# A change to a kernel

A Trainium2 kernel in raw Bass. Each change is traced through the code before it is run; then its result is given, and at the end why.

## The inputs

From the reference program:

~~~python
kernel_name = 'mk_decoder_preln_d1_seqx_r4_4d487b'
~~~

The reference program's inputs, by name, type and shape:

~~~text
x: float32 [8, 256, 256]
ctx_1024: float32 [8, 256, 256]
itok_SxS2_0_2016: int32 [256, 256]
L0_attn_Wq: float32 [256, 256]
L0_attn_Wk: float32 [256, 256]
L0_attn_Wv: float32 [256, 256]
L0_attn_Wo: float32 [256, 256]
L0_attn_gw: float32 [1, 16]
L0_attn_sw: float32 [1, 16]
L0_xattn_igate_w: float32 [8, 768]
L0_xattn_igate_b: float32 [8]
L0_xattn_fgate_w: float32 [8, 768]
L0_xattn_fgate_b: float32 [8]
L0_xattn_rpe: float32 [2017, 256]
L0_xattn_ln_w: float32 [256]
L0_xattn_ln_b: float32 [256]
L0_ffn_rn_g: float32 [256]
L0_ffn_rn_b: float32 [256]
L0_ffn_router_w: float32 [8, 256]
L0_ffn_router_b: float32 [8]
L0_ffn_ln_g: float32 [8, 256]
L0_ffn_ln_b: float32 [8, 256]
L0_ffn_w1: float32 [8, 256, 1024]
L0_ffn_b1: float32 [8, 1024]
L0_ffn_w2: float32 [8, 1024, 256]
L0_ffn_b2: float32 [8, 256]
~~~

## The kernel

This version passes the check below. Parts that the changes do not touch are left out, as marked.

~~~python
from contextlib import ExitStack
import numpy as np
import concourse.bass as bass
from concourse import mybir
from concourse.bass import ds
F32 = mybir.dt.float32
I32 = mybir.dt.int32
ALU = mybir.AluOpType
ACT = mybir.ActivationFunctionType
AX = mybir.AxisListType.X
P = 128
B, S, D = 8, 256, 256
T = B * S // P
HA, DA = 16, 16
HX, DX = 8, 32
E, I = 8, 1024
KC = D // P
HC = HA // KC
XC = HX // KC
# ... lines 20 to 29 left out
NRING = 24
# ... lines 31 to 61 left out
class Chain:
    def __init__(self, eng, sem, base=0):
        self.eng, self.sem, self.n, self.base = eng, sem, 0, base
    def __call__(self, ins):
        self.n += 1
        ins.then_inc(self.sem, 1)
        self.eng.wait_ge(self.sem, self.base + self.n)
def build(nc, x_d, ctx_d, ctxr_d, idx_d, cst_d, wqT_d, wkT_d, wvT_d, woT_d, wk_d, gw_d, sw_d, wg_d, gb_d,
          rpe_d, lnw_d, lnb_d, rng_d, rnb_d, rw_d, rb_d, lg_d, lb_d, w1_d, b1_d, w2_d, b2_d, out_d):
    ctx = ExitStack()
    with ctx:
        phase = ExitStack()
        held = []
        def sem(name):
            h = phase.enter_context(nc.semaphore(name))
            held.append(h)
            return h
# ... lines 79 to 82 left out
        def next_phase():
            with nc.Block() as block:
                @block.sync
                def _(sp):
                    for h in held:
                        sp.sem_clear(h)
            held.clear()
            phase.close()
        def sems(name, n=2):
            return [sem(f"{name}{k}") for k in range(n)]
# ... lines 93 to 100 left out
        hm16 = cst[:, C_HM16:C_HM16 + HC]
        hm32 = cst[:, C_HM32:C_HM32 + XC]
        X = sb("X", [P, T, D])
        QT = sb("QT", [P, KC, B, S])
        KH = sb("KH", [P, (NBLK + 1) * HX * B])
        RING = sb("RING", [P, NRING * D])
# ... lines 107 to 109 left out
        PET = sb("PET", [P, 3, 512])
        GT = sb("GT", [P, 2, 2, HX, B])
        hopi = sb("hopi", [P, NBLK], I32)
        EX = sb("EX", [P, 2, HX * B])
        AT = sb("AT", [P, 2, HX * B])
        psum = [ctx.enter_context(nc.psum_tensor(f"ps{k}", [P, 512], F32)) for k in range(8)]
        slots = sb("slots", [P, 2 * T], I32)
        tile_e = sb("tile_e", [P, NT], I32)
        m_dram = nc.dram_tensor("run_max", [HX * B, S], F32).ap()
        rows_dram = nc.dram_tensor("slot_rows", [NT * P, ROW], F32).ap()
        class Carve:
            def __init__(self, t, size):
                self.t, self.at, self.size = t, 0, size
            def __call__(self, *shape):
                n = int(np.prod(shape))
                a = self.t[:, self.at:self.at + n]
                self.at += n
                assert self.at <= self.size, (self.at, self.size)
                names = [f"d{k}" for k in range(len(shape))]
                if len(shape) == 1:
                    return a
                kw = {k: s for k, s in zip(names, shape)}
                return a.rearrange(f"p ({' '.join(names)}) -> p {' '.join(names)}", **kw)
        def bank(k, *shape):
            n = int(np.prod(shape))
            a = psum[k][:, 0:n]
            if len(shape) == 1:
                return a
            names = [f"d{j}" for j in range(len(shape))]
            return a.rearrange(f"p ({' '.join(names)}) -> p {' '.join(names)}", **dict(zip(names, shape)))
        def passes(eng, step):
            with eng.Fori(0, B // 2 - 1) as i:
                step(i, False)
            step(B // 2 - 1, True)
        cu = Carve(U, U_W)
        ce = Carve(PET[:, :, :].rearrange("p a b -> p (a b)"), 3 * 512)
        wqT, wkT, woT = cu(KC, D), cu(KC, D), cu(KC, D)
        wvx = cu(KC, D + 2 * HA)
        wg6 = cu(6, 2 * HX)
        gbias = cu(2 * HX)
        gwc, swc, swb = cu(1), cu(1), cu(HC)
# ... lines 151 to 156 left out
        v2 = [[cu(HA, 2 * DA), cu(HA, 2 * DA)], [cu(HA, 2 * DA), ce(HA, 2 * DA)]]
        vx = [cu(2, D + 2 * HA) for _ in range(2)]
        am = [cu(2, 4, P) for _ in range(2)]
        sm = [cu(KC, P) for _ in range(2)]
        qblk = [cu(2, HC, P) for _ in range(2)]
# ... lines 162 to 169 left out
        eg = [cu(2, 2 * HA) for _ in range(2)]
        lgg = [cu(2, HA) for _ in range(2)]
        gc = [cu(2, HA) for _ in range(2)]
        coef = [cu(2, HA) for _ in range(2)]
# ... lines 174 to 180 stand in the diff
        mv2_r, rstd2_r, q_r = sems("mv2_r"), sems("rstd2_r"), sems("q_r")
        eg_r, g_r, lg_r, gc_r, vp_r = sems("eg_r"), sems("g_r"), sems("lg_r"), sems("gc_r"), sems("vp_r")
        qb_r, av_d, att_r, cx_r, gct_r, lgx_r = sems("qb_r"), sems("av_d"), sems("att_r"), sems("cx_r"), sems("gct_r"), sems("lgx_r")
        T_full, T_cp, P_full, P_cp = sems("T_full"), sems("T_cp"), sems("P_full"), sems("P_cp")
# ... lines 185 to 188 left out
        def rows_of(n):
            if n < NFIRST or NFIRST + NRING <= n < NPRE + NRING:
                k = n if n < NFIRST else n - NRING
                return KH[:, k * D:(k + 1) * D]
            k = (n - NFIRST if n < NPRE else n - NPRE - NRING) % NRING
            return RING[:, k * D:(k + 1) * D]
# ... lines 195 to 201 left out
        with nc.Block() as block:
            @block.sync
            def _(sp):
                sp.dma_start(hopi[:, :], idx_d).then_inc(ld_idx, 16)
                prime(sp, T_cp, P_cp, S_cp, att_r)
                sp.dma_start(X[:, 0:4], x_d[0:2].rearrange("b (c p) d -> p (b c) d", p=P)).then_inc(ld_x, 16)
                sp.dma_start(cst[:, :], cst_d).then_inc(ld_cst, 16)
                for dst, src in ((wqT, wqT_d), (wkT, wkT_d), (wvx[:, :, 0:D], wvT_d), (woT, woT_d), (wkN, wk_d)):
                    sp.dma_start(dst, src.rearrange("(k p) n -> p k n", p=P)).then_inc(ld_w, 16)
                sp.dma_start(wg6, wg_d.rearrange("(k p) n -> p k n", p=P)).then_inc(ld_w, 16)
# ... lines 212 to 218 stand in the diff
                        sp.sem_inc(sp_on, 1)
                        sp.dma_start(cx[u], ctx_d[ds(2 * i + u, 1)].rearrange("o (c p) d -> p (o c) d", p=P)) \
                            .then_inc(cx_r[u], 16)
            @block.gpsimd
            def _(pool):
                pool.wait_ge(ld_idx, 16)
                for n in range(NPRE + NRING):
                    gather(pool, n)
            @block.tensor
            def _(pe):
                pe.wait_ge(ld_w, 16 * 9)
                pe.wait_ge(ld_cst, 16)
                pe.wait_ge(w_ready, 1)
                for k in range(KC):
                    for o in range(KC):
                        mm = pe.matmul(bank(0, 512)[:, k * HA + o * HC:k * HA + (o + 1) * HC],
                                       wkN[:, o, k * P:(k + 1) * P], swb, start=True, stop=True)
                mm.then_inc(w_full, 1)
                pe.wait_ge(w_ready, 2)
# ... lines 238 to 242 left out
                with pe.Fori(0, B // 2) as i:
# ... lines 244 to 262 left out
                    def cum(u):
                        pe.wait_ge(lg_r[u], i + 1)
                        pe.wait_ge(P_cp[u], PU * i + P_CUM + 1)
                        o = bank(4 * u + 1, 2, HA)
# ... lines 267 to 269 left out
                    def state(u):
# ... lines 271 to 273 left out
                        for j in range(KC):
                            mm = pe.matmul(o[:, j, :], ktok[u][:, j * P:(j + 1) * P],
                                           packed(v2[u][0])[:, j * XC:(j + 1) * XC],
                                           start=True, stop=True)
                        mm.then_inc(P_full[u], 1)
                    def score(u, n):
# ... lines 280 to 284 left out
                        pe.matmul(bank(4 * u + 2, 512), kT[u][:, j, c * P:(c + 1) * P],
                                  qblk[u][:, n // 2 % 2, half:HC:2, :],
                                  start=True, stop=True).then_inc(S_full[u], 1)
                    def values(u, n):
# ... lines 289 to 297 left out
                        for hh in range(4):
                            mm = pe.matmul(o[32 * hh:32 * hh + 32], v2[u][c][:, j * HC + 2 * hh + half, :],
# ... lines 300 to 328 left out
                    def gates(u, part):
# ... lines 330 to 341 left out
                        if part == 1:
# ... lines 343 to 349 left out
                    both(p_tok, wvx, D + 2 * HA, 0, P_V0)
                    both(p_tok, wvx, D + 2 * HA, 1, P_V1)
# ... lines 352 to 366 left out
            def _(act):
                act.preload_act_table_set("natural_log_exp_and_others")
                def rs(i, u, ready, done, link):
                    act.wait_ge(ready[u], i + 1)
                    link(nc.scalar.activation(rstd[u], mv[u][:, :, 1], ACT.Ln, bias=eps_ap[:, 0:1]))
                    nc.scalar.activation(rstd[u], rstd[u], ACT.Exp, scale=-0.5).then_inc(done[u], 1)
# ... lines 373 to 376 left out
                def step(i, last):
                    link = Chain(act, ch_a, HEAD + i * CHAIN)
                    def t_copy(u, dsts, use):
                        act.wait_ge(T_full[u], TU * i + use + 1)
                        for dst in dsts:
                            ins = nc.scalar.activation(dst, bank(4 * u, KC, S), ACT.Copy)
                        ins.then_inc(T_cp[u], 1)
                    def p_copy(u, dst, shape, use):
                        act.wait_ge(P_full[u], PU * i + use + 1)
                        nc.scalar.activation(dst, bank(4 * u + 1, *shape), ACT.Copy).then_inc(P_cp[u], 1)
# ... lines 387 to 392 left out
                    for c in range(2):
                        for u in range(2):
                            p_copy(u, vx[u][:, c, :], (D + 2 * HA,), P_V0 + c)
                    for u in range(2):
                        act.wait_ge(P_cp[u], PU * i + P_V1 + 1 + 1)
                        nc.scalar.activation(eg[u], vx[u][:, :, D:D + 2 * HA], ACT.Exp, scale=-1.0).then_inc(eg_r[u], 1)
# ... lines 399 to 409 left out
                    for u in range(2):
                        act.wait_ge(S_full[u], SU * i + 6)
                        nc.scalar.activation(lgx[u], lgg[u].unsqueeze(3).to_broadcast([P, 2, HA, DA]), ACT.Copy)                             .then_inc(lgx_r[u], 1)
# ... lines 413 to 418 left out
                        rs(i, u, mv2_r, rstd2_r, link)
                    for u in range(2):
                        t_copy(u, [QT[:, :, ds(2 * i + u, 1), :].squeeze(2) if not last else QT[:, :, 2 * i + u, :], qT[u]], T_Q)
                    assert last or link.n == CHAIN
# ... lines 423 to 440 stand in the diff
                pads = [0]
                for u in range(2):
                    for c in range(2):
                        ins = nc.vector.memset(v2[u][c], 0.0)
                def stats(i, u, done, link):
                    t0 = 4 * i + 2 * u
                    spacer()
                    for c in range(2):
                        ins = nc.vector.bn_stats(st[u][:, c, :], X[:, ds(t0 + c, 1)].rearrange("p o d -> p (o d)"))
# ... lines 450 to 454 left out
                def norm(i, u, dst, ready, done):
                    dve.wait_ge(ready[u], i + 1)
                    t0 = 4 * i + 2 * u
                    for c in range(2):
                        ins = nc.vector.tensor_scalar(dst[u][:, c, :], X[:, ds(t0 + c, 1)].rearrange("p o d -> p (o d)"),
                                                      mv[u][:, c, 0:1], rstd[u][:, c:c + 1], ALU.subtract, ALU.mult)
                    ins.then_inc(done[u], 1)
                link = Chain(dve, ch_v, 1)
                dve.wait_ge(ld_x, 16)
                for u in range(2):
# ... lines 465 to 471 stand in the diff
                    def blocks(u, m):
                        c, j = m // 2, m % 2
                        if m == 0:
# ... lines 475 to 477 left out
                        q = qT[u][:, j, c * P:(c + 1) * P].unsqueeze(1).to_broadcast([P, HC, P])
                        nc.vector.tensor_tensor(qblk[u][:, m % 2], q, hm16.unsqueeze(2).to_broadcast([P, HC, P]),
                                                ALU.mult).then_inc(qb_r[u], 1)
# ... lines 481 to 483 left out
                    for u in range(2):
                        dve.wait_ge(eg_r[u], i + 1)
                        link(nc.vector.tensor_scalar(eg[u], eg[u], 1.0, None, ALU.add))
                        link(nc.vector.reciprocal(eg[u], eg[u]))
                        nc.vector.tensor_scalar(coef[u], eg[u][:, :, 0:HA], 1e-6, None, ALU.max).then_inc(g_r[u], 1)
                    def masked(u, n):
# ... lines 490 to 492 left out
                        nc.vector.tensor_tensor(am[u][:, n % 2], bank(4 * u + 2, 4, P),
                                                tri.unsqueeze(1).to_broadcast([P, 4, P]), ALU.mult) \
# ... lines 495 to 497 left out
                    for u in range(2):
                        dve.wait_ge(P_full[u], PU * i + P_CUM + 1)
                        ins = nc.vector.tensor_scalar(gc[u], bank(4 * u + 1, 2, HA), -30.0, 30.0, ALU.max, ALU.min)
                        ins.then_inc(P_cp[u], 1)
                        dve.wait_ge(lg_r[u], i + 1)
                        link(nc.vector.tensor_tensor(coef[u], vx[u][:, :, D + HA:D + 2 * HA], eg[u][:, :, HA:2 * HA],
                                                     ALU.mult))
                    for u in range(2):
                        dve.wait_ge(gc_r[u], i + 1)
                        link(nc.vector.tensor_scalar(gc[u], gc[u], 1e-6, None, ALU.add))
                        link(nc.vector.reciprocal(eg[u][:, :, 0:HA], gc[u]))
                        link(nc.vector.tensor_tensor(coef[u], coef[u], eg[u][:, :, 0:HA], ALU.mult))
                        for c in range(2):
                            ins = nc.vector.tensor_tensor(packed(v2[u][c]),
                                                          vx[u][:, c, 0:D].rearrange("p (a s e) -> p a s e", s=2, e=DA),
                                                          coef[u][:, c, :].rearrange("p (a s) -> p a s", s=2).unsqueeze(3)
                                                          .to_broadcast([P, HA // 2, 2, DA]), ALU.mult)
                        ins.then_inc(vp_r[u], 1)
                    for n in range(1, SU):
# ... lines 517 to 527 left out
                        if n == 1:
                            for u in range(2):
                                dve.wait_ge(P_full[u], PU * i + P_STATE + 1)
                                ins = nc.vector.tensor_tensor(sm[u], bank(4 * u + 1, KC, P),
                                                              blkm.unsqueeze(1).to_broadcast([P, KC, P]), ALU.mult)
# ... lines 533 to 537 left out
                    for u in range(2):
                        dve.wait_ge(gct_r[u], i + 1)
                        dve.wait_ge(av_d[u], SU * i + SU)
                        nc.vector.scalar_tensor_tensor(xnT[u], gcT[u], 1e-6, bank(4 * u + 3, KC, S), ALU.add, ALU.mult) \
                            .then_inc(att_r[u], 1)
                    for u in range(2):
                        dve.wait_ge(P_full[u], PU * i + P_OUT + 1)
                        xt = X[:, ds(4 * i + 2 * u, 2), :]
                        nc.vector.tensor_tensor(xt, bank(4 * u + 1, 2, D), xt, ALU.add).then_inc(P_cp[u], 1)
# ... lines 547 to 551 left out
                    for u in range(2):
                        dve.wait_ge(P_full[u], PU * i + P_GATE + 1)
                        for c in range(2):
                            o = GT[:, c, :, :, ds(2 * i + u, 1)].rearrange("p g h o -> p (g h) o")
                            ins = nc.vector.tensor_tensor(o, bank(4 * u + 1, 2, 2 * HX)[:, c, :].unsqueeze(2),
                                                          gbias.unsqueeze(2), ALU.add)
# ... lines 558 to 564 stand in the diff
        turned, prod = sem("turned"), sem("prod")
        pet_r, kh_cp = sems("pet_r"), sems("kh_cp")
        NPAIR = (NBLK + 1) // 2
        NGRP = (NBLK + GRP - 1) // GRP
# ... lines 569 to 572 left out
            return sum(16 * (min(NBLK, (k + 1) * GRP) - k * GRP) for k in range(g % NGS, g + 1, NGS))
        def turn_copy(copy, wait, q):
            wait(turned, q + 1)
            if q >= 3:
# ... lines 577 to 582 stand in the diff
            n = min(NBLK, (g + 1) * GRP)
            wait(prod, (n + 1) // 2)
            w = (n - g * GRP) * HX * B
            if g >= NMIX:
# ... lines 587 to 593 left out
            for k in range(2):
                n0, n1 = max(1, g * GRP + 4 * k), g * GRP + 4 * k + 4
                w = n1 - n0
                ins = nc.vector.copy_predicated(out[:, 4 * k + 4 - w:4 * k + 4],
                                                tri.bitcast(I32)[:, n0 - 1:n1 - 1].unsqueeze(2).to_broadcast([P, w, HX * B]),
# ... lines 599 to 609 left out
        with nc.Block() as block:
# ... lines 611 to 616 left out
            def _(pool):
                for n in range(NPRE + NRING, NBLK):
                    last = n - NRING if n >= NPRE + 2 * NRING else n - NPRE - NRING + NFIRST
# ... lines 620 to 622 left out
            def _(pe):
# ... lines 624 to 635 left out
                def products(q):
# ... lines 637 to 640 left out
                    pet = PET[:, q % 3, :].rearrange("p (n j m) -> p n j m", n=2, j=KC)
                    for n in tiles(q):
                        for j in range(KC):
                            if g < NMIX:
                                o = mixed(g)[n % GRP // 4].rearrange("p n (j h b) s -> p n j h b s", j=KC, h=XC)[:, n % 4, j]
                                if n == 0:
                                    rhs = QBLK[:, j, :, :, S - 1:S].to_broadcast([P, XC, B, 2])
                                else:
                                    rhs = QBLK[:, j, :, :, n - 1:S - n + 1:S - 2 * n]
                            else:
                                o = bank(4 + 2 * (g % 2), GRP, KC, XC, B)[:, n % GRP, j]
                                rhs = QBLK[:, j, :, :, n - 1]
                            mm = pe.matmul(o, pet[:, n % 2, j, :], rhs, start=True, stop=True, skip_group_check=True)
                    mm.then_inc(prod, 1)
# ... lines 655 to 683 stand in the diff
                for g in range(2):
                    for c in range(2):
                        mm = pe.transpose(bank(0, 2, 2, P)[0:R, g, c, :], GT[:, c, g].rearrange("p h b -> p (h b)"), ident)
                mm.then_inc(r_full, 1)
# ... lines 688 to 693 left out
            def _(act):
# ... lines 695 to 697 left out
                nc.scalar.activation(r_l, r_t, ACT.Exp, scale=-1.0).then_inc(r_ach, 1)
# ... lines 699 to 701 left out
                nc.scalar.activation(EX[:, :, :], bank(2, 2, R), ACT.Exp, scale=-1.0)
            @block.vector
            def _(dve):
# ... lines 705 to 710 left out
                link(nc.vector.tensor_tensor_scan(r_F, r_one, r_t, 0.0, ALU.mult, ALU.add))
                link(nc.vector.tensor_tensor(r_a, ig, r_F, ALU.subtract))
                nc.vector.tensor_tensor_scan(r_M, r_a, r_a, -3.0e38, ALU.max, ALU.max).then_inc(r_nm, 1)
                dve.wait_ge(r_nm, 1)
                nc.vector.tensor_tensor(r_ml, r_F, r_M, ALU.add)
                nc.vector.tensor_copy(r_rev[:, 0:P], r_a[:, S - 1:P - 1:-1]).then_inc(r_am, 1)
                dve.wait_ge(r_tt, 1)
# ... lines 718 to 743 stand in the diff
        h_cp, var_r, mrs_r, hn_r, x2_r = sems("h_cp"), sems("var_r"), sems("mrs_r"), sems("hn_r"), sems("x2_r")
        m_ch, m_ach = sem("m_ch"), sem("m_ach")
        AU, BU = 4, 3
        with nc.Block() as block:
# ... lines 748 to 759 stand in the diff
                        sp.wait_ge(A_full[u], AU * i + 1)
                        sp.sem_inc(sp_on, 1)
                        sp.wait_ge(v1_r[u], i + 1)
                        sp.sem_inc(sp_on, 1)
                        sp.dma_start(mx[u][:, 0].rearrange("p h d -> p (h d)"),
                                     ctx_d[ds(2 * i + u, 1), 0:P].rearrange("o p d -> p (o d)")).then_inc(mx_r[u], 16)
                        sp.dma_start(mx[u][:, 1].rearrange("p h d -> p (h d)"),
                                     ctxr_d[ds(2 * i + u, 1)].rearrange("o p d -> p (o d)")).then_inc(mx_r[u], 16)
                        for j in range(KC):
                            sp.wait_ge(ex_r[j], 2 * i + u + 1)
# ... lines 770 to 779 stand in the diff
                ins.then_inc(m_cst, 1)
                pool.wait_ge(m_cst, 1)
                def mask(i, u, j):
                    pool.wait_ge(ex_r[j], 2 * i + u + 1 + 1)
                    nc.gpsimd.tensor_tensor(Dm[j][:, :, 0:P], Dm[j][:, :, 0:P],
                                            tri.unsqueeze(1).to_broadcast([P, XC, P]), ALU.mult)
                    nc.gpsimd.tensor_tensor(Dm[j][:, :, S:S + P], Dm[j][:, :, S:S + P],
                                            trirev.unsqueeze(1).to_broadcast([P, XC, P]), ALU.mult) \
                        .then_inc(dec_r[j], 1)
                def residual(i, u):
                    pool.wait_ge(hn_r[u], i + 1)
                    h = tmp[u].rearrange("p a b -> p (a b)")[:, 0:2 * D].rearrange("p (c d) -> p c d", c=2)
                    nc.gpsimd.tensor_tensor(h, h, lnwb.unsqueeze(1).to_broadcast([P, 2, D]), ALU.mult).then_inc(x2_r[u], 1)
                    pool.wait_ge(x2_r[u], 3 * i + 1 + 1)
                    nc.gpsimd.tensor_tensor(h, h, lnbb.unsqueeze(1).to_broadcast([P, 2, D]), ALU.add).then_inc(x2_r[u], 1)
                    pool.wait_ge(x2_r[u], 3 * i + 2 + 1)
                    xt = X[:, ds(4 * i + 2 * u, 2), :]
                    nc.gpsimd.tensor_tensor(xt, xt, h, ALU.add).then_inc(x2_r[u], 1)
# ... lines 798 to 809 left out
            def _(pe):
# ... lines 811 to 818 left out
                def score(i, u, m):
# ... lines 820 to 826 left out
                    if q < 2:
                        rhs = QBLK[:, j, 2 * q:2 * q + 2, b, :].rearrange("p h o s -> p h (o s)")
                        lhs = mk[u][:, j, 0:P]
                    else:
                        rhs = QBLK[:, j, :, b, P:S].rearrange("p h o s -> p h (o s)")
                        lhs = mk[u][:, j, P:S]
                    pe.matmul(o, lhs, rhs, start=True, stop=True).then_inc((B_full if m % 2 else A_full)[u], 1)
                def values(i, u, j):
# ... lines 835 to 838 left out
                    for hh in range(XC):
                        h = j * XC + hh
                        for c in range(2):
                            o = bank(4 * u + 2 + c, HX, NVX)[:, h, :]
                            mm = pe.matmul(o, Dm[j][:, hh, c * P:(c + 1) * P], v1[u][:, 0, h, :],
                                           start=True, stop=(c == 0), skip_group_check=True)
                        mm = pe.matmul(o, Dm[j][:, hh, S:S + P], v1[u][:, 1, h, :],
# ... lines 846 to 873 left out
            def _(act):
# ... lines 875 to 878 left out
                def vals(i, u):
                    act.wait_ge(h_cp[u], i + 1)
                    nc.scalar.activation(v1[u][:, :, :, 0:DX], mx[u], ACT.Copy).then_inc(v1_r[u], 1)
                def decay(i, u, j, link):
# ... lines 883 to 891 left out
                    nc.scalar.activation(Dm[j], Dm[j], ACT.Exp, scale=-1.0).then_inc(ex_r[j], 1)
                def rs(i, u, link):
                    act.wait_ge(var_r[u], i + 1)
                    link(nc.scalar.activation(hmu[u], hmu[u], ACT.Ln, bias=eps_ap[:, 0:1], scale=1.0 / DX))
                    nc.scalar.activation(hmu[u], hmu[u], ACT.Exp, scale=-0.5).then_inc(mrs_r[u], 1)
# ... lines 897 to 919 left out
            def _(dve):
                def weights(i, u, m):
# ... lines 922 to 935 left out
                    if q == 2:
                        nc.vector.tensor_tensor(tt[:, :, ::-1], sc[:, :, ::-1], kh, ALU.add).then_inc(cpd, 1)
                    else:
                        nc.vector.tensor_tensor(tt, sc, kh, ALU.add).then_inc(cpd, 1)
# ... lines 940 to 942 left out
                    nc.vector.tensor_tensor(d, tt, d, ALU.mult).then_inc(c_r[j], 1)
                def finish(i, u, link):
# ... lines 945 to 969 left out
                    nc.vector.tensor_reduce(out=hmf, in_=sq, op=ALU.add, axis=AX).then_inc(var_r[u], 1)
                def scale(i, u):
# ... lines 972 to 1023 left out
        f_ld, f_w, f_rb = sem("f_ld"), sem("f_w"), sem("f_rb")
        fmv_r, frs_r, zt_r = sems("fmv_r", FS), sems("frs_r", FS), sems("zt_r", FS)
        FT_full, FT_cp, FL_full, FL_cp = sems("FT_full", FS), sems("FT_cp", FS), sems("FL_full", FS), sems("FL_cp", FS)
        f_ch, f_ach, f_df, f_ex, f_cb = sem("f_ch"), sem("f_ach"), sem("f_df"), sem("f_ex"), sem("f_cb")
        f_ct, f_cc, f_bb, f_pk, f_ps, f_sl = sem("f_ct"), sem("f_cc"), sem("f_bb"), sem("f_pk"), sem("f_ps"), sem("f_sl")
        f_wt, f_sc, f_x, f_st = sem("f_wt"), sem("f_sc"), sem("f_x"), sem("f_st")
        with nc.Block() as block:
            @block.sync
            def _(sp):
# ... lines 1033 to 1041 left out
                sp.dma_start(out_d[0:B * S].rearrange("(t p) d -> p t d", p=P), X[:, :, :]).then_inc(f_st, 16)
                sp.dma_start(out_d[B * S:B * S + P], X[:, 0]).then_inc(f_st, 16)
# ... lines 1044 to 1046 left out
            def _(pool):
                pool.wait_ge(f_sl, 1)
                pool.wait_ge(f_cb, 1)
                for u in range(FS):
                    pool.wait_ge(FT_cp[u], B // FS + 1)
                for k in range(2 * T):
                    pool.indirect_dma_start(out=rows_dram, out_offset=bass.IndirectOffsetOnAxis(ap=slots[:, k:k + 1], axis=0),
                                            in_=ZR[:, k % T, :], in_offset=None).then_inc(f_sc, 16)
                pool.wait_ge(f_sc, 16 * 2 * T)
            @block.tensor
            def _(pe):
# ... lines 1058 to 1079 left out
                pe.matmul(bank(1, T * E), ones, picked.rearrange("p t e -> p (t e)"), start=True, stop=True).then_inc(f_ps, 1)
# ... lines 1081 to 1092 left out
            def _(act):
                with act.Fori(0, B // FS) as i:
                    link = Chain(act, f_ach, FS * i)
                    for u in range(FS):
                        act.wait_ge(fmv_r[u], i + 1)
                        link(nc.scalar.activation(frs[u], fmv[u][:, :, 1], ACT.Ln, scale=1 + LN_EPS, bias=eps_ap[:, 1:2]))
                        nc.scalar.activation(frs[u], frs[u], ACT.Exp, scale=-0.5).then_inc(frs_r[u], 1)
                    for u in range(FS):
                        act.wait_ge(FT_full[u], i + 1)
                        nc.scalar.activation(ZR[:, ds(2 * FS * i + 2 * u, 2), 0:D], hid[u], ACT.Copy)
                        nc.scalar.activation(zs[u], bank(u, KC, S), ACT.Copy).then_inc(FT_cp[u], 1)
# ... lines 1104 to 1110 left out
            def _(dve):
# ... lines 1112 to 1116 left out
                for k in range(KC):
                    nc.vector.tensor_scalar(rnbb[:, k, :], ones, rnbc[:, k:k + 1], None, ALU.mult)
                    ins = nc.vector.tensor_scalar(rwp[:, k, :], rwT[:, k, :], rngc[:, k:k + 1], None, ALU.mult)
                ins.then_inc(f_w, 1)
                dve.wait_ge(f_rb, 1)
                nc.vector.tensor_tensor(rbb, bank(7, E), rbb, ALU.add)
                FCHAIN = FS
                with dve.Fori(0, B // FS) as i:
                    link = Chain(dve, f_ch, FCHAIN * i)
                    def tokens(u, c):
                        return X[:, ds(2 * FS * i + 2 * u + c, 1)].rearrange("p o d -> p (o d)")
# ... lines 1128 to 1136 left out
                    for u in range(FS):
                        dve.wait_ge(frs_r[u], i + 1)
                        dve.wait_ge(FT_cp[u], i + 1)
                        for c in range(2):
                            ins = nc.vector.tensor_scalar(hid[u][:, c, :], tokens(u, c), fmv[u][:, c, 0:1],
                                                          frs[u][:, c:c + 1], ALU.subtract, ALU.mult)
                        ins.then_inc(zt_r[u], 1)
                    for u in range(FS):
                        dve.wait_ge(FL_full[u], i + 1)
                        nc.vector.tensor_tensor(LG[:, ds(2 * FS * i + 2 * u, 2), :], bank(4 + u, 2, E),
                                                rbb.unsqueeze(1).to_broadcast([P, 2, E]), ALU.add).then_inc(FL_cp[u], 1)
                    assert link.n == FCHAIN, link.n
                for u in range(FS):
                    dve.wait_ge(FL_cp[u], B // FS + 1)
                link = Chain(dve, f_ch, FCHAIN * (B // FS))
                iota = cst[:, C_IOTA:C_IOTA + E].unsqueeze(1).to_broadcast([P, T, E])
                def wide(a):
                    return a.unsqueeze(2).to_broadcast([P, T, E])
                src = LG
                for k, m in enumerate((M1, M2)):
                    link(nc.vector.tensor_reduce(out=m, in_=src, op=ALU.max, axis=AX))
                    link(nc.vector.tensor_tensor(EQ, src, wide(m), ALU.is_ge))
                    link(nc.vector.tensor_tensor(EQ, EQ, iota, ALU.mult))
                    link(nc.vector.tensor_reduce(out=IX, in_=EQ, op=ALU.min, axis=AX))
                    link(nc.vector.tensor_tensor(OH[k], iota, wide(IX), ALU.is_equal))
                    if k == 0:
                        link(nc.vector.tensor_scalar(LG2, OH[0], -3.0e38, None, ALU.mult))
                        link(nc.vector.tensor_tensor(LG2, LG2, LG, ALU.add))
                        src = LG2
                nc.vector.tensor_tensor(picked, OH[0], OH[1], ALU.add).then_inc(f_pk, 1)
                nc.vector.tensor_tensor(M2, M2, M1, ALU.subtract).then_inc(f_df, 1)
                dve.wait_ge(f_ps, 1)
                link(nc.vector.tensor_copy(count, bank(1, T, E).rearrange("p t e -> p e t")))
                link(nc.vector.tensor_tensor_scan(upto.rearrange("p e t -> p (e t)"), cst[:, C_RESET:C_RESET + E * T],
                                                  count.rearrange("p e t -> p (e t)"), 0.0, ALU.mult, ALU.add))
                link(nc.vector.tensor_tensor(over, upto[:, :, T - 1:T].to_broadcast([P, E, T]),
                                             cst[:, C_CNT:C_CNT + T].unsqueeze(1).to_broadcast([P, E, T]), ALU.is_gt))
                link(nc.vector.tensor_reduce(out=ntile, in_=over, op=ALU.add, axis=AX))
                link(nc.vector.tensor_tensor_scan(tile_end, ones[:, 0:E], ntile, 0.0, ALU.mult, ALU.add))
                link(nc.vector.tensor_tensor(open_, tile_end.unsqueeze(1).to_broadcast([P, NT, E]),
                                             cst[:, C_TILE:C_TILE + NT].unsqueeze(2).to_broadcast([P, NT, E]), ALU.is_le))
                link(nc.vector.tensor_reduce(out=tile_f, in_=open_, op=ALU.add, axis=AX))
                nc.vector.tensor_scalar(tile_e[:, :], tile_f, float(E - 1), None, ALU.min)
                link(nc.vector.tensor_tensor(base, tile_end, ntile, ALU.subtract))
                link(nc.vector.tensor_scalar(base, base, float(P), -1.0, ALU.mult, ALU.add))
                link(nc.vector.tensor_tensor(upto, upto, count, ALU.subtract))
                link(nc.vector.tensor_tensor(slot_of, upto.rearrange("p e t -> p t e"),
                                             base.unsqueeze(1).to_broadcast([P, T, E]), ALU.add))
                link(nc.vector.tensor_tensor(slot_of, bank(0, T, E), slot_of, ALU.add))
                for k in range(2):
                    link(nc.vector.tensor_tensor(EQ, OH[k], slot_of, ALU.mult))
                    link(nc.vector.tensor_reduce(out=slot_f[:, k * T:(k + 1) * T], in_=EQ, op=ALU.add, axis=AX))
                nc.vector.tensor_copy(slots[:, :], slot_f).then_inc(f_sl, 1)
                dve.wait_ge(f_ex, 1)
                link(nc.vector.tensor_scalar(PR, M2, 1.0, None, ALU.add))
                link(nc.vector.reciprocal(PR, PR))
                link(nc.vector.tensor_tensor(M2, M2, PR, ALU.mult))
                link(nc.vector.tensor_tensor(OH[0], OH[0], wide(PR), ALU.mult))
                link(nc.vector.tensor_tensor(OH[1], OH[1], wide(M2), ALU.mult))
                nc.vector.tensor_tensor(comb, OH[0], OH[1], ALU.add).then_inc(f_cb, 1)
                dve.wait_ge(f_bb, 1)
# ... lines 1198 to 1204 stand in the diff
        meta = [cg(1 + E) for _ in range(2)]
        hT = [cg(KC, P) for _ in range(2)]
        w1c = [QT[:, u].rearrange("p b s -> p (b s)").rearrange("p (k n) -> p k n", k=KC) for u in range(2)]
        gel = [cg(NI, P) for _ in range(2)]
# ... lines 1209 to 1212 left out
        Z_full, h_r, w1_v, w1_a, U_full, gel_r, Y_full, y_r, put = counters = [
            sem(n) for n in ("Z_full", "h_r", "w1_v", "w1_a", "U_full", "gel_r", "Y_full", "y_r", "put")]
        z_ld, meta_ld, scat = sems("z_ld"), sems("meta_ld"), sem("scat")
# ... lines 1216 to 1229 left out
        with nc.Block() as block:
# ... lines 1231 to 1250 left out
            def _(pool):
                def step(n, u, i):
                    pool.wait_ge(y_r, done(n))
                    nc.gpsimd.tensor_tensor(pool_pad[:, 2 * u:2 * u + 1], ones[:, 0:1], ones[:, 1:2], ALU.mult)
                    pool.indirect_dma_start(out=out_d, out_offset=bass.IndirectOffsetOnAxis(ap=tok[:, u:u + 1], axis=0),
                                            in_=ysb[u], in_offset=None, bounds_check=B * S + P - 1, oob_is_err=True,
                                            compute_op=ALU.add).then_inc(scat, 16)
                    pool.wait_ge(scat, 16 * (n + 1))
                    nc.gpsimd.tensor_tensor(pool_pad[:, 2 * u + 1:2 * u + 2], ones[:, 0:1], ones[:, 1:2], ALU.mult) \
# ... lines 1260 to 1319 left out
            def _(dve):
                def weights(n, u, i):
# ... lines 1322 to 1326 left out
                    nc.vector.tensor_scalar(b1c[u], b1s[:, one(e), :].rearrange("p o n -> p (o n)"), 1.0, None,
                                            ALU.mult).then_inc(w1_v, 1)
# ... lines 1329 to 1339 left out
                def step(n, u, i):
# ... lines 1341 to 1348 left out
                    nc.vector.tensor_scalar(ysb[u], bank(7, 2, D)[:, u], meta[u][:, ds(e + 1, 1)], None,
                                            ALU.mult).then_inc(y_r, 1)
# ... lines 1351 to 1377 left out
~~~

## The check

Each version is built for the chip and then run in the instruction-level simulator with its race detector on. The run must end, and the outputs must be finite and agree with the reference within bounds. A version can fail by a data race, a semaphore race, a deadlock, NaN or inf, wrong values, a read of memory that it has not written, or a refusal by the build. The simulator fills memory that was never written with NaN and refuses most reads of bytes that still belong to an earlier tile.

## Change 1, to the kernel above

~~~diff
--- before.py
+++ after.py
@@ -174,7 +174,7 @@
         wkN = qblk[0][:, 0, 0:4, :].rearrange("p a (b c) -> p (a b c)", b=1).rearrange("p (k n) -> p k n", k=KC)
         sp_on = ctx.enter_context(nc.semaphore("sp_on"))
         gat = [ctx.enter_context(nc.semaphore(f"gathered{k}")) for k in range(NGS)]
-        ld_idx, ld_cst, ld_x, ld_w = sem("ld_idx"), sem("ld_cst"), sem("ld_x"), sem("ld_w")
+        ld_idx, ld_cst, ld_x, ld_xr, ld_w = sem("ld_idx"), sem("ld_cst"), sem("ld_x"), sem("ld_xr"), sem("ld_w")
         w_ready, w_full = sem("w_ready"), sem("w_full")
         ch_v, ch_a = sem("ch_v"), sem("ch_a")
         mv_r, rstd_r, xn_r = sems("mv_r"), sems("rstd_r"), sems("xn_r")
@@ -212,7 +212,7 @@
                 sp.dma_start(gbias, gb_d.partition_broadcast(P)).then_inc(ld_w, 16)
                 sp.dma_start(gwc, gw_d).then_inc(ld_w, 16)
                 sp.dma_start(swc, sw_d).then_inc(ld_w, 16)
-                sp.dma_start(X[:, 4:T], x_d[2:B].rearrange("b (c p) d -> p (b c) d", p=P)).then_inc(ld_x, 16)
+                sp.dma_start(X[:, 4:T], x_d[2:B].rearrange("b (c p) d -> p (b c) d", p=P)).then_inc(ld_xr, 16)
                 with sp.Fori(0, B // 2) as i:
                     for u in range(2):
                         sp.wait_ge(T_cp[u], TU * i + 1)
@@ -423,18 +423,9 @@
                 passes(act, step)
             @block.vector
             def _(dve):
-                dve.wait_ge(ld_cst, 16)
-                dve.wait_ge(ld_w, 16 * 9)
                 nc.vector.memset(eps_ap[:, 0:1], LN_EPS)
                 nc.vector.memset(eps_ap[:, 1:2], LN_EPS ** 2)
                 nc.vector.memset(wvx[:, :, D:D + 2 * HA], 0.0).then_inc(ch_v, 1)
-                nc.vector.tensor_scalar(swb, hm16, swc, None, ALU.mult).then_inc(w_ready, 1)
-                nc.vector.tensor_tensor(wg6[:, 2:4, :], wg6[:, 2:4, :], wg6[:, 4:6, :], ALU.add)
-                dve.wait_ge(ch_v, 1)
-                for k in range(KC):
-                    nc.vector.tensor_scalar(wvx[:, k, D + k * HC:D + (k + 1) * HC], hm16, gwc, None, ALU.mult)
-                dve.wait_ge(w_full, 1)
-                nc.vector.tensor_copy(wvx[:, :, D + HA:D + 2 * HA], bank(0, KC, HA)).then_inc(w_ready, 1)
                 def spacer():
                     nc.vector.memset(pad_v[:, pads[0] % 8:pads[0] % 8 + 1], 0.0)
                     pads[0] += 1
@@ -465,7 +456,16 @@
                     stats(0, u, mv_r, link)
                 for u in range(2):
                     norm(0, u, xna, rstd_r, xn_r)
-                dve.wait_ge(ld_x, 32)
+                dve.wait_ge(ld_cst, 16)
+                dve.wait_ge(ld_w, 16 * 9)
+                nc.vector.tensor_scalar(swb, hm16, swc, None, ALU.mult).then_inc(w_ready, 1)
+                nc.vector.tensor_tensor(wg6[:, 2:4, :], wg6[:, 2:4, :], wg6[:, 4:6, :], ALU.add)
+                dve.wait_ge(ch_v, 1)
+                for k in range(KC):
+                    nc.vector.tensor_scalar(wvx[:, k, D + k * HC:D + (k + 1) * HC], hm16, gwc, None, ALU.mult)
+                dve.wait_ge(w_full, 1)
+                nc.vector.tensor_copy(wvx[:, :, D + HA:D + 2 * HA], bank(0, KC, HA)).then_inc(w_ready, 1)
+                dve.wait_ge(ld_xr, 16)
                 HEAD, CHAIN = 3, 16
                 def step(i, last):
                     link = Chain(dve, ch_v, HEAD + i * CHAIN)
@@ -558,7 +558,6 @@
                         ins.then_inc(P_cp[u], 1)
                     assert last or link.n == CHAIN, link.n
                 passes(dve, step)
-        next_phase()
         QBLK = U[:, 0:KC * XC * B * S].rearrange("p (j h b s) -> p j h b s", j=KC, h=XC, b=B)
         KHv = KH[:, :].rearrange("p (s h b) -> p s h b", h=HX, b=B)
         qblk_v, qblk_a, late_cp, filled = sem("qblk_v"), sem("qblk_a"), sem("late_cp"), sem("filled")
@@ -577,6 +576,9 @@
                 wait(prod, q - 2)
             w = len(tiles(q)) * KC * P
             copy(PET[:, q % 3, 0:w], bank(q % 4, 512)[:, 0:w]).then_inc(pet_r[q % 2], 1)
+        QP = P // 2
+        def query_parts(part):
+            return slice(part * QP, (part + 1) * QP), slice(S - (part + 1) * QP, S - part * QP)
         def mixed(g):
             return [bank(4 + 2 * (g % 2) + k, GRP // 2, HX * B, 2) for k in range(2)]
         def group_copy(copy, wait, g):
@@ -655,29 +657,40 @@
                 for q in range(NPAIR + 2):
                     if q < NPAIR:
                         turn(q)
-                    if q == 2:
-                        pe.wait_ge(qblk_v, 1)
-                        pe.wait_ge(qblk_a, 1)
+                    if q >= 2 and (q == 2 or (q - 2) * 2 % QP == 0 and (q - 2) * 2 <= P - QP):
+                        pe.wait_ge(qblk_v, (q - 2) * 2 // QP + 1)
+                        pe.wait_ge(qblk_a, (q - 2) * 2 // QP + 1)
                     if q >= 2:
                         products(q - 2)
             @block.scalar
             def _(act):
-                for h in range(XC):
-                    ins = nc.scalar.activation(QBLK[:, 1, h], QT[:, 1], ACT.Copy, scale=hm32[:, h:h + 1])
-                ins.then_inc(qblk_a, 1)
+                for part in range(P // QP):
+                    for sl in query_parts(part):
+                        for h in range(XC):
+                            ins = nc.scalar.activation(QBLK[:, 1, h, :, sl], QT[:, 1, :, sl], ACT.Copy, scale=hm32[:, h:h + 1])
+                    ins.then_inc(qblk_a, 1)
                 copies(lambda o, a: nc.scalar.activation(o, a, ACT.Copy), act.wait_ge, 0)
             @block.vector
             def _(dve):
-                for h in range(XC):
-                    ins = nc.vector.tensor_scalar(QBLK[:, 0, h], QT[:, 0], hm32[:, h:h + 1], None, ALU.mult)
-                ins.then_inc(qblk_v, 1)
+                for part in range(P // QP):
+                    for sl in query_parts(part):
+                        for h in range(XC):
+                            ins = nc.vector.tensor_scalar(QBLK[:, 0, h, :, sl], QT[:, 0, :, sl], hm32[:, h:h + 1], None,
+                                                          ALU.mult)
+                    ins.then_inc(qblk_v, 1)
                 copies(nc.vector.tensor_copy, dve.wait_ge, 1)
-        next_phase()
         R = HX * B
-        cr = Carve(RING, NRING * D)
+        cr = Carve(RING[:, 4096:], NRING * D - 4096)
         r_t, r_l, r_F, r_a, r_M, r_ml, r_rev, r_one = [cr(S)[0:R] for _ in range(8)]
         r_full, r_ch, r_ab, r_ln, r_nm, r_am = sem("r_full"), sem("r_ch"), sem("r_ab"), sem("r_ln"), sem("r_nm"), sem("r_am")
         r_tt, r_dma, r_ach = sem("r_tt"), sem("r_dma"), sem("r_ach")
+        cp = Carve(PET[:, :, :].rearrange("p a b -> p (a b)"), 3 * 512)
+        v1 = [cp(2, HX, DX + 1) for _ in range(2)]
+        lnwb = cp(D)
+        rwT, rngc, rnbc, rbb = cp(KC, E), cp(KC), cp(KC), cp(E)
+        kept = cp.at - (KC * E + 2 * KC + E)
+        lnbb = QT[:, :, :, :].rearrange("p j b s -> p (j b s)")[:, KC * B * S - D:]
+        m_ld = sem("m_ld")
         with nc.Block() as block:
             @block.tensor
             def _(pe):
@@ -718,26 +731,27 @@
                 nc.vector.tensor_scalar(AT[:, :, :], bank(1, 2, R), -1.0, None, ALU.mult)
             @block.sync
             def _(sp):
+                sp.dma_start(lnwb, lnw_d.partition_broadcast(P)).then_inc(m_ld, 16)
+                sp.dma_start(lnbb, lnb_d.partition_broadcast(P)).then_inc(m_ld, 16)
+                sp.dma_start(rwT, rw_d.rearrange("(k p) n -> p k n", p=P)).then_inc(m_ld, 16)
+                sp.dma_start(rngc, rng_d).then_inc(m_ld, 16)
+                sp.dma_start(rnbc, rnb_d).then_inc(m_ld, 16)
+                sp.dma_start(rbb, rb_d.partition_broadcast(P)).then_inc(m_ld, 16)
+                sp.wait_ge(m_ld, 16 * 6)
                 sp.wait_ge(r_nm, 1)
                 sp.dma_start(m_dram, r_M).then_inc(r_dma, 16)
                 sp.wait_ge(r_dma, 16)
         co = Carve(RING, NRING * D)
         cq = Carve(QT[:, :, :, :].rearrange("p j b s -> p (j b s)"), KC * B * S)
-        cp = Carve(PET[:, :, :].rearrange("p a b -> p (a b)"), 3 * 512)
         NVX = DX + 1
         mx = [co(2, HX, DX) for _ in range(2)]
         mk = [co(KC, S) for _ in range(2)]
         nm = [co(XC, S) for _ in range(2)]
         Dm = [cq(XC, S + P) for _ in range(2)]
         tmp = [co(2, 512) for _ in range(2)]
-        v1 = [cp(2, HX, NVX) for _ in range(2)]
         pst = [cq(2, HX) for _ in range(2)]
         hmu = [cq(2, HX) for _ in range(2)]
-        lnwb = cp(D)
-        rwT, rngc, rnbc, rbb = cp(KC, E), cp(KC), cp(KC), cp(E)
-        kept = cp.at - (KC * E + 2 * KC + E)
-        lnbb = cq(D)
-        m_ld, m_cst, m_par = sem("m_ld"), sem("m_cst"), sem("m_par")
+        m_cst = sem("m_cst")
         mx_r, nm_r, v1_r, mk_r = sems("mx_r"), sems("nm_r"), sems("v1_r"), sems("mk_r")
         A_full, B_full, A_cp, B_cp = sems("A_full"), sems("B_full"), sems("A_cp"), sems("B_cp")
         ex_r, dec_r, c_r, pv_r = sems("ex_r"), sems("dec_r"), sems("c_r"), sems("pv_r")
@@ -748,12 +762,6 @@
             @block.sync
             def _(sp):
                 prime(sp, A_full, v1_r, ex_r, pv_r, h_cp, A_cp, B_cp, x2_r)
-                sp.dma_start(rwT, rw_d.rearrange("(k p) n -> p k n", p=P)).then_inc(m_par, 16)
-                sp.dma_start(rngc, rng_d).then_inc(m_par, 16)
-                sp.dma_start(rnbc, rnb_d).then_inc(m_par, 16)
-                sp.dma_start(rbb, rb_d.partition_broadcast(P)).then_inc(m_par, 16)
-                sp.dma_start(lnwb, lnw_d.partition_broadcast(P)).then_inc(m_ld, 16)
-                sp.dma_start(lnbb, lnb_d.partition_broadcast(P)).then_inc(m_ld, 16)
                 m_v = m_dram.rearrange("(h b) s -> b h s", b=B)
                 with sp.Fori(0, B // 2) as i:
                     for u in range(2):
@@ -770,10 +778,8 @@
                             sp.sem_inc(sp_on, 1)
                             sp.dma_start(nm[j], m_v[ds(2 * i + u, 1), j * XC:(j + 1) * XC].rearrange("o h s -> (o h) s")
                                          .partition_broadcast(P)).then_inc(nm_r[j], 16)
-                sp.wait_ge(m_par, 16 * 4)
             @block.gpsimd
             def _(pool):
-                pool.wait_ge(m_ld, 32)
                 nc.gpsimd.tensor_scalar(lnwb, lnwb, 1.0, None, ALU.add)
                 for u in range(2):
                     ins = nc.gpsimd.memset(v1[u][:, :, :, DX:NVX], 1.0)
@@ -1198,7 +1204,6 @@
                 for t in range(0, T, 2):
                     ins = nc.vector.tensor_tensor(X[:, t:t + 2, :], bank(t // 2, 2, D), X[:, t:t + 2, :], ALU.add)
                 ins.then_inc(f_x, 1)
-        next_phase()
         NI = I // P
         cg = Carve(RING, NRING * D)
         z_in = [cg(D) for _ in range(2)]
~~~

### Trace

1. Hunks in order.
- A new semaphore `ld_xr`; the second X load, into `X[:, 4:T]`, increments it.
- The weight preparation on the vector queue (`swb`, `wg6`, `wvx` columns, bank 0) moves below the first `stats`/`norm`; `ld_x` 32 becomes `ld_xr` 16.
- `next_phase()` goes after phase 1, after the turn/product block and before the expert phase.
- QBLK is written in two column parts, with `qblk_v`/`qblk_a` reaching 2, and PE waits twice.
- `cr` moves to RING from column 4096. `cp` (v1, lnwb, rwT, rngc, rnbc, rbb) is carved earlier, `lnbb` moves to the tail of QT, and six loads move into the row block on `m_ld`; `m_par` goes.

2. X loads. The first load increments `ld_x` by 16, and `dve.wait_ge(ld_x, 16)` precedes `stats(0, u)`, which reads X tiles 0 to 3. Before, two loads shared this semaphore, and the Trainium skill's page on DMA warns that increments of two DMAs in flight can together meet such a wait. Now only one load feeds each semaphore. Tiles 4 to 15 are guarded by `dve.wait_ge(ld_xr, 16)` before the passes. A wait for `ld_x` 32 in an unseen line would hang; none is printed.

3. Chain counts. `memset(wvx...)` raises `ch_v` to 1. `Chain(dve, ch_v, 1)` then waits for 2 and 3, if each `stats` links once as `HEAD = 3` requires. No moved instruction increments `ch_v`, so `HEAD` still fits. The moved `dve.wait_ge(ch_v, 1)` is already met, and the first link's wait for 2 needs the memset's increment as well. So the `wvx` memset is complete before the tensor_scalar writes over it.

4. Could the moved block deadlock? The vector queue runs `stats`, whose `mv_r` lets ACT do `rs(0, ...)`; `norm` waits for `rstd_r`. ACT needs only `eps_ap`, `mv` and `ch_a` there. No printed line makes it wait for PE first. PE sits at `pe.wait_ge(w_ready, 1)`. After `norm`, the vector queue gives `w_ready` 1, PE computes bank 0 and gives `w_full`, and the copy gives `w_ready` 2. The order is acyclic.

5. Do writes now ahead of the loads collide with them? `memset(wvx[:, :, D:D+2*HA])` covers columns 256 to 287 of each 288-wide row; the load writes `wvx[:, :, 0:D]`, columns 0 to 255. The bytes are disjoint. The `v2` memsets touch separate `cu` pieces and PET, neither a load destination. `wkN` lies in `qblk[0]`, and `norm` writes `xna`, whose carve is left out, as are those of `eps_ap` and `pad_v`. Nothing printed places them over `qblk` or `cst`.

6. `eps_ap` on ACT: the memsets precede the `wvx` memset on the strict-FIFO vector queue, and the chain's wait for `ch_v` stands between them and the statistics that raise `mv_r`. ACT's read therefore follows.

7. Removed `next_phase()`. It held a Block with clears, then closed the semaphores. Does anything order the phases now? Each phase is still in its own `with nc.Block()`. The row block and the following block already stood without `next_phase()`, and there `mx` was loaded over RING bytes that held `r_*`, after primed waits only. The clears themselves also depended on the preceding Block having finished. So the Block end carries the order between phases.

8. Are values or names reused? Later phases create fresh names (`qblk_v`, `turned`, `r_full`, `mx_r`, `Z_full`), with no printed duplicate. Count through the fourth part: about 55 in phase 1, 10 for turn/product, 9 for rows, about 38 after that, with `sp_on` and `gat` on top. That is near 120, under the 256 on the core, of which some are reserved. The final two phases hold fewer: 19 printed singles and pairs of f plus 7·FS, then about 14.

9. QBLK parts. QP = 64. Part 0 writes columns 0–63 and 192–255; part 1 writes 64–127 and 128–191. Together they cover all 256. QT slices have the same shape `[P, 8, 64]`, so operands match. Which columns does PE read? For n = 0, column 255. For n ≥ 1, start n−1, step 256−2n: columns n−1 and 255−n. n = 1 reads 0 and 254; n = 63 reads 62 and 192, the last of part 0. n = 64 reads 63 and 191, so it needs part 1.

10. When does PE wait? With p = q−2, the waits fall at p = 0 (value 1) and at p = 32, where 64 % 64 = 0 and 64 ≤ 64 (value 64//64+1 = 2). Products p covers n = 2p and 2p+1, as `pet[:, n % 2]` and `wait(prod, (n + 1) // 2)` imply; `tiles` itself is left out. So p = 31 covers 62 and 63, and p = 32 covers 64 and 65 after the second wait. The pure group reads n−1, later still. p = 64 gives 128 > 64, and no wait for 3 is made. The boundary is exact.

11. Does each increment cover its part? `ins` is the last of eight instructions per part on a FIFO engine, on ACT and on the vector engine alike. Both queues finish both parts before `copies`, so PE's waits are fed without needing the products. PE reading part 0 while part 1 is written shares no byte, though the strided spans interleave.

12. `cr`: 6144 − 4096 = 2048 columns, eight pieces of 256 = 2048; the assert holds. In the next block `mx` 1024, `mk` 1024, `nm` 2048 end at 4096, so `r_*` falls under `tmp`, after the Block end.

13. PET: v1 takes 2·528 = 1056, then lnwb to 1312, then rwT 16, rngc 2, rnbc 2, rbb 8, to 1340 ≤ 1536. Carve order is unchanged, so `kept` is 1312 as before. Are PET's products still being read when the loads begin? PET's readers are in the turn/product block, which has ended; the printed row-block lines use GT, EX, AT and RING, not PET.

14. `lnbb` is QT columns 3840–4095. `Dm` takes 3072, `pst` 32 and `hmu` 32, ending at 3136: disjoint. QT's readers (the QBLK writes) are in the earlier block.

15. Lost waits. `pool.wait_ge(m_ld, 32)` and `m_par` go; `sp.wait_ge(m_ld, 16 * 6)` in the row block counts exactly six loads at their full sum, before that Block ends. So `tensor_scalar(lnwb, ...)` on gpsimd in the next block reads landed bytes. `r_nm` does not depend on SP, so the wait ahead of it cannot cycle.

16. Expert phase: scatter is waited by `f_sc`; the wait for `f_st` lies in left-out lines, but the old clear of `f_st` also needed it to be finished.

17. Weighing: no printed access is left unordered and no count is short. The riskiest new access is PE's read of column 191 at n = 64, closed by the wait for value 2 at q = 34. What remains open is unseen carves of `xna` and `eps_ap`. The forecast is a pass.

Verdict before the run: it passes the check (chance of passing: 84 in 100).

### Result

The version passed the check.

## Why change 1 passed

A near version failed with a semaphore race:

~~~text
SemaphoreRace: SP (I-72) increments semaphore 114:ld_x from 16 to 32 and is not ordered after DVE (I-958)'s wait for it >= 16, which can be met by SP (I-61) (incremented it to 16) and also by this update: on hardware the wait may pass after either.
~~~

From that version to this one:

~~~diff
--- before.py
+++ after.py
@@ -175,5 +175,5 @@
         sp_on = ctx.enter_context(nc.semaphore("sp_on"))
         gat = [ctx.enter_context(nc.semaphore(f"gathered{k}")) for k in range(NGS)]
-        ld_idx, ld_cst, ld_x, ld_w = sem("ld_idx"), sem("ld_cst"), sem("ld_x"), sem("ld_w")
+        ld_idx, ld_cst, ld_x, ld_xr, ld_w = sem("ld_idx"), sem("ld_cst"), sem("ld_x"), sem("ld_xr"), sem("ld_w")
         w_ready, w_full = sem("w_ready"), sem("w_full")
         ch_v, ch_a = sem("ch_v"), sem("ch_a")
@@ -213,5 +213,5 @@
                 sp.dma_start(gwc, gw_d).then_inc(ld_w, 16)
                 sp.dma_start(swc, sw_d).then_inc(ld_w, 16)
-                sp.dma_start(X[:, 4:T], x_d[2:B].rearrange("b (c p) d -> p (b c) d", p=P)).then_inc(ld_x, 16)
+                sp.dma_start(X[:, 4:T], x_d[2:B].rearrange("b (c p) d -> p (b c) d", p=P)).then_inc(ld_xr, 16)
                 with sp.Fori(0, B // 2) as i:
                     for u in range(2):
@@ -466,5 +466,5 @@
                 dve.wait_ge(w_full, 1)
                 nc.vector.tensor_copy(wvx[:, :, D + HA:D + 2 * HA], bank(0, KC, HA)).then_inc(w_ready, 1)
-                dve.wait_ge(ld_x, 32)
+                dve.wait_ge(ld_xr, 16)
                 HEAD, CHAIN = 3, 16
                 def step(i, last):
~~~

The likeliest break was `dve.wait_ge(ld_x, 16)`. The change takes `dve.wait_ge(ld_w, 16 * 9)` and the rest of the weight preparation from in front of it, so that statistics on X tiles 0 to 3 can start early.

The near version made that move but let both X loads increment `ld_x`. Its message names the pair: the second increment, "from 16 to 32" by SP (I-72), is not ordered after DVE (I-958)'s wait for 16, and either update can meet that wait. The Trainium skill's DMA page gives the same rule: with two DMAs in flight on one semaphore, a partial count does not say which load landed.

This version sends the load of `X[:, 4:T]` to `ld_xr` and waits `dve.wait_ge(ld_xr, 16)` before the passes. Each semaphore now has one load and is awaited at its full sum.

The passing kernel also shared `ld_x`. Its `ld_w` wait stood ahead of the wait for 16, and those loads follow the first X load on SP. What kept that version from the report is not shown by a message.

The QBLK parts hold because the first read of part 1, column 191 at n = 64, follows PE's wait for 2 at q = 34.

The trace in hindsight. The forecast was right. Step 2 decided it, naming the shared-semaphore hazard that the near run reports.

Step 8 is false in one count: "19 printed singles and pairs of f" should be 18 singles (3 + 5 + 6 + 4) and no pairs; the 7·FS is right. Its claim about the final two phases assumes a phase end in left-out lines.

Step 5 rested on unseen carves of `xna`, `eps_ap` and `pad_v`, and step 16 on an unseen `f_st` wait. The pass settles for the simulator that these cause no reported fault, that the removed `next_phase()` calls are harmless here and that the moved block does not deadlock. It settles nothing about the chip.

To carry over. When a wait for part of a semaphore's total is moved ahead of other waits, check which DMAs increment that semaphore and whether a later one could meet the count; one semaphore per separately awaited load removes the doubt.
